# A change to a kernel

A Trainium2 kernel in raw Bass for eight cores. Each change is traced through the code before it is run; then its result is given, and at the end why.

## The inputs

The reference program's inputs, by name, type and shape, before any split over the cores:

~~~text
L0_attn_a_x: float32 [2, 2048, 256]
L0_attn_a_wq: float32 [256, 48]
L0_attn_a_wk: float32 [256, 48]
L0_attn_a_wv: float32 [256, 256]
L0_attn_a_wo: float32 [256, 256]
L0_attn_a_head_dirs: float32 [16, 3]
L0_attn_a_scale: float32 [1]
L0_attn_b_w_qkv: float32 [768, 256]
L0_attn_b_b_qkv: float32 [768]
L0_attn_b_w_out: float32 [256, 256]
L0_attn_b_b_out: float32 [256]
L0_ffn_router_w: float32 [256, 8]
L0_ffn_router_b: float32 [8]
L0_ffn_expert_w: float32 [8, 256, 256]
L0_ffn_expert_b: float32 [8, 256]
~~~

## The kernel

This version passes the check below. Parts that the changes do not touch are left out, as marked.

~~~python
from contextlib import ExitStack
import numpy as np
import concourse.bass as bass
from concourse import mybir
F32 = mybir.dt.float32
BF16 = mybir.dt.bfloat16
ALU = mybir.AluOpType
ACT = mybir.ActivationFunctionType
AX = mybir.AxisListType.X
ds = bass.ds
P = 128
N_CORES = 8
B, T, C, H = 2, 2048, 256, 16
HD = C // H
KC = C // P
NT = T // P
CH = 4
NCH = NT // CH
CW = CH * P
# ... lines 20 to 22 left out
OWN_TILES = OWN // P
CHUNK_STEPS = 3
LN_EPS = 1e-5
MASKED = -1e30
BANK = 512
A_TERMS = [(0, 0), (0, 1), (0, 2), (1, 0), (1, 1), (2, 0)]
A_D = 4
A_ROWS = A_D * len(A_TERMS)
# ... lines 31 to 33 left out
RING1, RING2 = 3, 3
# ... lines 35 to 37 left out
PAIRS = NT // 2
# ... lines 39 to 42 left out
    def __init__(self, eng, sem, base=0):
        self.eng, self.sem, self.base, self.n = eng, sem, base, 0
# ... lines 45 to 48 left out
def hybrid_kernel(nc, io):
    with ExitStack() as whole:
        def sb(name, shape, dt=F32, ctx=whole):
            return ctx.enter_context(nc.sbuf_tensor(name, shape, dt))
        def ps(name, shape, dt=F32, ctx=whole):
            return ctx.enter_context(nc.psum_tensor(name, shape, dt))
        VO = sb("VO", [P, H, NT, HD])
# ... lines 56 to 58 left out
        X = sb("X", [P, NT, C])
        own_out = X[:, CH:CH + OWN_TILES, :]
        parts_a = {s: nc.dram_tensor(f"parts_a_{s}", [H, len(A_TERMS), A_D, T], BF16).ap() for s in "qk"}
        parts_b = {s: nc.dram_tensor(f"parts_b_{s}", [H, 3, HD, T], BF16).ap() for s in "qk"}
# ... lines 63 to 77 left out
        def normalise_tile(out, tile):
            return nc.vector.tensor_scalar(out, X[:, ds(tile, 1), :].rearrange("p a n -> p (a n)"),
                                           MEAN[:, ds(tile, 1)], RS[:, ds(tile, 1)], ALU.subtract, ALU.mult)
        def rstd_stage(name):
            with ExitStack() as ctx:
                rooted = ctx.enter_context(nc.semaphore(name + "_rooted"))
                with nc.Block() as block:
                    @block.scalar
                    def _(act):
                        nc.scalar.activation(RS[:], RS[:], ACT.Sqrt).then_inc(rooted, 1)
                    @block.vector
                    def _(dve):
                        dve.wait_ge(rooted, 1)
                        nc.vector.reciprocal(RS[:], RS[:])
        def buffers_a(ctx):
            q1 = [sb(f"aa_q1_{i}", [P, T], BF16, ctx=ctx) for i in range(2)]
            k1 = [sb(f"aa_k1_{i}", [P, T], BF16, ctx=ctx) for i in range(2)]
            q2 = [sb(f"aa_q2_{i}", [P, T], BF16, ctx=ctx) for i in range(2)]
            k2 = [sb(f"aa_k2_{i}", [P, T], BF16, ctx=ctx) for i in range(2)]
            vst = [sb(f"aa_vst{i}", [P, NT, 32], ctx=ctx) for i in range(2)]
            upper = sb("aa_upper", [P, BANK], ctx=ctx)
            identb = sb("aa_identb", [P, P], BF16, ctx=ctx)
            mparts = sb("aa_mparts", [P, P], BF16, ctx=ctx)
# ... lines 101 to 109 stand in the diff
                st = stats_scratch("pa", ctx)
                wqk = sb("pa_wqk", [P, KC, 112], ctx=ctx)
                wv = sb("pa_wv", [P, KC, C], ctx=ctx)
                spread = sb("pa_spread", [112, P], ctx=ctx)
                qscale = sb("pa_qscale", [P, 1], ctx=ctx)
                xn = sb("pa_xn", [P, CH, C], ctx=ctx)
                xnT = [sb(f"pa_xnT{i}", [P, KC, CW], ctx=ctx) for i in range(2)]
# ... lines 117 to 133 stand in the diff
                    def _(sp):
                        def load_rows(c):
                            sp.dma_start(X[:, c * CH:(c + 1) * CH, :],
                                         io["x"][c * CW:(c + 1) * CW].rearrange("(t p) c -> p t c", p=P)).then_inc(x_in[c], 16)
# ... lines 138 to 146 left out
                        sp.dma_start(own[:], io["own"]).then_inc(later_in, 16)
                        sp.dma_start(wo[:], io["wo"].rearrange("(k p) n -> p k n", p=P)).then_inc(later_in, 16)
                        sp.wait_ge(cleared, 1)
                        sp.dma_start(upper[:, BANK - P:], io["masks"][0]).then_inc(later_in, 16)
                        n_store = 2 * len(A_TERMS)
                        def store(c, which):
# ... lines 153 to 174 stand in the diff
                        for v in vst:
                            link(nc.gpsimd.memset(v[:], 0.0))
                            nc.gpsimd.memset(v[:, :, HD], 1.0)
                        nc.gpsimd.memset(mparts[:].bitcast(mybir.dt.uint32), 0)
                        nc.gpsimd.memset(zeros[:], 0.0)
                        nc.gpsimd.memset(rsum[:], 0.0)
                        pool.wait_ge(ident_in, 16)
                        nc.gpsimd.tensor_copy(identb[:], identf[:])
                    @block.vector
                    def _(dve):
# ... lines 185 to 187 left out
                        def normalise(n):
                            dve.wait_ge(rooted, n + 1)
                            scales = RS[:, ds(n * CH, CH)]
                            nc.vector.reciprocal(scales, scales).then_inc(scales_ready, 1)
                            dve.wait_ge(scales_ready, n + 1)
# ... lines 193 to 198 stand in the diff
                        for n in range(NCH):
                            if n + 1 < NCH:
# ... lines 201 to 216 stand in the diff
                            act.wait_ge(stat_steps, (n + 1) * CHUNK_STEPS)
                            scales = RS[:, ds(n * CH, CH)]
                            nc.scalar.activation(scales, scales, ACT.Sqrt).then_inc(rooted, 1)
                        def copy_turned(n, par):
                            act.wait_ge(transposed, n + 1)
                            nc.scalar.activation(xnT[par][:], psT[:], ACT.Copy).then_inc(xnT_ready, 1)
# ... lines 223 to 225 left out
                        root(1)
                        for n in range(NCH):
                            if n + 1 < NCH:
# ... lines 229 to 242 stand in the diff
                            pe.wait_ge(xnT_ready, n)
                            for t in range(CH):
                                pe.wait_ge(normed, n * CH + (t + 1))
# ... lines 246 to 251 stand in the diff
                        for n in range(NCH):
                            tokens = xnT[n % 2]
                            pe.wait_ge(xnT_ready, n + 1)
                            pe.wait_ge(q_taken, n)
                            for k in range(KC):
                                last = nc.tensor.matmul(psQ[0:112, :], wqk[:, k, :], tokens[:, k, :], start=(k == 0), stop=(k == KC - 1))
                            last.then_inc(q_ready, 1)
# ... lines 259 to 265 stand in the diff
                                for k in range(KC):
# ... lines 267 to 272 stand in the diff
            m0 = max(0, -(-(first_tile - strip) // CH))
            if m0 >= CH:
                return None
            moving = weights.rearrange("p (m j n) -> p m j n", j=CH, n=P)[:, m0:, strip, :]
# ... lines 277 to 283 stand in the diff
            first_unit = {i: n for n, (i, _, _) in reversed(list(enumerate(units2)))}
            last_unit = {i: n for n, (i, _, _) in enumerate(units2)}
            pt_bufs = 4
# ... lines 287 to 297 stand in the diff
                mrow = sb("aa_mrow", [3 * NT, P], BF16, ctx=ctx)
                u = sb("aa_u", [P, BANK], ctx=ctx)
                ps1 = [ps(f"aa_ps1_{i}", [P, BANK], ctx=ctx) for i in range(RING1)]
                ps2 = [ps(f"aa_ps2_{i}", [P, BANK], ctx=ctx) for i in range(RING2)]
                acc = ps("aa_acc", [P, BANK], ctx=ctx)
                psT = ps("aa_psT", [P, CH, P], ctx=ctx)
                psM = psT[:, 0, :].bitcast(BF16)[:, 0:P]
# ... lines 305 to 311 stand in the diff
                m_turned, m_row, m_in = sem("m_turned"), sem("m_row"), sem("m_in")
                v_copied, acc_copied = sem("v_copied"), sem("acc_copied")
                u_turned, normalised = sem("u_turned"), sem("normalised")
                summed, max_steps = sem("summed"), sem("max_steps")
                max_links, split_links = CH, 5
                def all_steps(eng, step):
                    for head in range(H):
                        step(head, head % 2, head // 2)
                def at_first(s):
                    return s == 0
                def has_head(s, n):
                    return s + n < H
# ... lines 324 to 338 stand in the diff
                        load(2, q1[0], k1[0], 0, in1[0])
                        load_max(0, 0)
                        def step(s, par, half):
                            if has_head(s, 3):
                                sp.wait_ge(ready1, n1 * (s + 2))
                                load(s + 3, q1[1 - par], k1[1 - par], 0, in1[1 - par])
                            if has_head(s, 1):
                                load_max(s + 1, 1 - par)
                            if has_head(s, 2):
                                sp.wait_ge(ready2, n2 * (s + 1))
                                load(s + 2, q2[par], k2[par], SIDE2, in2[par])
                        all_steps(sp, step)
                    @block.vector
                    def _(dve):
                        link = Linked(dve, exchanged)
                        def own_chunk_first(chunk, kept):
# ... lines 355 to 357 left out
                            for c in range(1, NCH):
                                mine = own[:, c:c + 1]
# ... lines 360 to 366 left out
                        def normalise(head):
                            dve.wait_ge(u_turned, head + 1)
                            nc.vector.reciprocal(rsum[:], u_view[:, :, :, HD]).then_inc(summed, 1)
                            dve.wait_ge(summed, head + 1)
                            nc.vector.tensor_tensor(head_out(head), u_view[:, :, :, 0:HD],
# ... lines 372 to 386 stand in the diff
                                steps(nc.vector.tensor_tensor(pmax[:, 0, CH * c:], pmax[:, 0, CH * c:], pmax[:, c, CH * c:], ALU.max))
                            dve.wait_ge(split, head * split_links)
                            steps(nc.vector.tensor_scalar(negmax[:], pmax[:, 0, :], -1.0, None, ALU.mult))
                        for head in range(H):
                            maxima(head)
# ... lines 392 to 396 left out
                        own_chunk_first(out_of(slice(0, H - 1)), kept_out[:, 0:H - 1, :])
                        normalise(H - 1)
                        dve.wait_ge(normalised, H)
                        own_chunk_first(out_of(slice(H - 1, H)), kept_out[:, H - 1:H, :])
                    @block.gpsimd
                    def _(pool):
# ... lines 403 to 409 left out
                        def copy_values(head, par):
                            src = VO[:, ds(head, 1), :, :].rearrange("p a t d -> p (a t) d")
                            nc.gpsimd.tensor_copy(vst[par][:, :, 0:HD], src).then_inc(v_copied, 1)
                        def split_max(head):
                            pool.wait_ge(max_steps, head * max_links + max_links)
                            pool.wait_ge(m_turned, head)
                            high, mid, low = (mparts[:, i * NT:(i + 1) * NT] for i in range(3))
# ... lines 417 to 424 left out
                        def step(s, par, half):
# ... lines 426 to 435 left out
                    def _(act):
                        def copy_acc(head):
                            act.wait_ge(pv_done, head * NT + NT)
                            act.wait_ge(u_turned, head)
                            nc.scalar.activation(u[:], acc[:], ACT.Copy).then_inc(acc_copied, 1)
                        def copy_max_row(head):
                            act.wait_ge(m_turned, head + 1)
                            act.wait_ge(m_in, head * 16)
                            nc.scalar.activation(mrow[:], psM[0:3 * NT, :], ACT.Copy).then_inc(m_row, 1)
                        copy_max_row(0)
                        def step(s, par, half):
                            for n, (i, c0, c1) in enumerate(units2):
# ... lines 448 to 454 left out
                                base = c1 - BANK
                                nc.scalar.activation(pt[i % pt_bufs][:, c0:c1], ps2[(s * n2 + n) % RING2][:, c0 - base:],
                                                     ACT.Exp).then_inc(exped, 1)
                        all_steps(act, step)
                        copy_acc(H - 1)
                    @block.tensor
                    def _(pe):
# ... lines 462 to 468 stand in the diff
                            nc.tensor.matmul(ps1[number % RING1][:, 0:c1 - c0], q1[head % 2][rows, i * P:(i + 1) * P], k1[head % 2][rows, c0:c1],
                                             start=True, stop=True).then_inc(ready1, 1)
                        def scores2(head, par, n, rows):
                            i, c0, c1 = units2[n]
                            number = head * n2 + n
                            if number >= RING2:
                                pe.wait_ge(exped, number - RING2 + 1)
                            nc.tensor.matmul(ps2[number % RING2][:, c0 - (c1 - BANK):], k2[par][rows, i * P:(i + 1) * P], q2[par][rows, c0:c1],
                                             start=True, stop=True).then_inc(ready2, 1)
                        def product(head, par, i):
# ... lines 479 to 484 left out
                            for j in range(CH):
                                mm = times_values(acc, j, vst[par][:, i, :], pt[i % pt_bufs][:], i, (i == 0, i == NT - CH + j))
# ... lines 487 to 492 left out
                                last = nc.tensor.transpose(psT[:, m, :], u[:, m * P:(m + 1) * P], identf[:])
                            last.then_inc(u_turned, 1)
                        def turn_max(head):
# ... lines 496 to 502 stand in the diff
                            scores1(number, whole)
                        def step(s, par, half):
                            pe.wait_ge(in2[par], half * 32 + 32)
                            pe.wait_ge(m_in, s * 16 + 16)
                            n, columns = min(ahead1 + s * n1, H * n1), 0
                            for m, (i, c0, c1) in enumerate(units2):
                                columns += c1 - c0
                                share = min(ahead1 + s * n1 + n1 * columns // sum(b - a for _, a, b in units2), H * n1)
                                scores2(s, par, m, half2 if n < H * n1 else whole)
# ... lines 512 to 536 left out
        def out_project_stage(name, w_name, b_name, load_next, n_chunks, w_early=None):
            with ExitStack() as ctx:
                def sem(n):
                    return ctx.enter_context(nc.semaphore(f"{name}_{n}"))
# ... lines 541 to 551 left out
                with nc.Block() as block:
                    @block.sync
                    def _(sp):
# ... lines 555 to 559 left out
                    if by_head:
                        @block.scalar
                        def _(act):
# ... lines 563 to 570 left out
                    def _(pe):
# ... lines 572 to 599 left out
                    def _(dve):
# ... lines 601 to 606 left out
                        def back(c):
# ... lines 608 to 612 left out
                            nc.vector.tensor_tensor(x_chunk, psY[c % 2][:], x_chunk, ALU.add).then_inc(added, 1)
# ... lines 614 to 622 left out
        def ffn_weights(name, ctx):
# ... lines 624 to 628 left out
            w_in = ctx.enter_context(nc.semaphore(f"{name}_w_in"))
            def load(sp):
                for k in range(KC):
                    sp.dma_start(ew[:, k, :, :], io["expert_w"][:, k * P:(k + 1) * P, :].rearrange("e p d -> p e d")).then_inc(w_in, 16)
                sp.dma_start(eb[:], io["expert_b"]).then_inc(w_in, 16)
                sp.dma_start(rw[:], io["router_w"].rearrange("(k p) n -> p k n", p=P)).then_inc(w_in, 16)
                sp.dma_start(rb[:], io["router_b"]).then_inc(w_in, 16)
                sp.dma_start(countdown[:], io["countdown"]).then_inc(w_in, 16)
            return (ew, eb, rw, rb, countdown, w_in), load
        def ffn_stage(name, weights, n_chunks, stats_after, load_next=None):
            ew, eb, rw, rb, countdown, w_in = weights
            HALF = NE // 2
            with ExitStack() as ctx:
                def sem(n):
                    return ctx.enter_context(nc.semaphore(f"{name}_{n}"))
# ... lines 644 to 671 left out
                with nc.Block() as block:
                    if load_next is not None:
                        @block.sync
                        def _(sp):
                            load_next(sp)
                    @block.scalar
                    def _(act):
                        def copy_turned(n, par):
                            act.wait_ge(turned, n + 1)
                            nc.scalar.activation(xnT[par][:], psT[:], ACT.Copy).then_inc(xnT_ready, 1)
                        def chunk(n, par, more):
# ... lines 683 to 685 left out
                            nc.scalar.activation(gateT[:], psG, ACT.Copy).then_inc(gateT_ready, 1)
# ... lines 687 to 692 left out
                    def _(pe):
# ... lines 694 to 700 left out
                        def expert_unit(n, par, u):
                            t, half = u // 2, u % 2
# ... lines 703 to 736 left out
                    def _(dve):
# ... lines 738 to 742 left out
                        def route(n):
# ... lines 744 to 747 left out
                            nc.vector.tensor_tensor(logit[:], logit[:], over_experts(top[:]), ALU.subtract).then_inc(shifted, 1)
# ... lines 749 to 759 left out
                        def chunk(n, more):
                            route(n)
                            link = Linked(dve, x_steps, n * x_links)
                            for u in range(units):
                                t, half = u // 2, u % 2
# ... lines 765 to 781 left out
        def project_b_weights(ctx):
            w = sb("pb_w", [P, KC, 3 * C], ctx=ctx)
            bias = sb("pb_bias", [P, 3 * C], ctx=ctx)
            w_in = ctx.enter_context(nc.semaphore("pb_w_in"))
            def load(sp):
                sp.dma_start(w[:], io["w_qkv"].rearrange("(k p) n -> p k n", p=P)).then_inc(w_in, 16)
                sp.dma_start(bias[:], io["b_qkv"]).then_inc(w_in, 16)
            return (w, bias, w_in), load
        def buffers_b(ctx):
# ... lines 791 to 795 left out
            vst = sb("ab_vst", [P, NT, 32], ctx=ctx)
            first_in = ctx.enter_context(nc.semaphore("ab_first_in"))
# ... lines 798 to 801 left out
        def load_q_stack(engine, q, head, cols, done):
            row = 0
            for part, terms in Q_RUNS:
                src = parts_b["q"][head:head + 1, part, :, cols].broadcast_to([terms, HD, cols.stop - cols.start])
                engine.dma_start(q[row:row + terms * HD, cols], src).then_inc(done, 16)
                row += terms * HD
        def load_k_stack(engine, k, head, cols, done):
            row = 0
            for terms in K_RUNS:
                src = parts_b["k"][head:head + 1, 0:terms, :, cols].rearrange("a e d t -> (a e d) t")
                engine.dma_start(k[row:row + terms * HD, cols], src).then_inc(done, 16)
                row += terms * HD
        def ffn_and_project_b_stage(ffn, proj, stacks_b):
            q0, k0, two, minus_one, per_right, vst, first_in = stacks_b
            ew, eb, rw, rb, countdown, f_in = ffn
            w, bias, w_in = proj
            PAIRS_E, HB = NE // 2, 2 * C // P
# ... lines 819 to 824 left out
            with ExitStack() as ctx:
                def sem(n):
                    return ctx.enter_context(nc.semaphore(f"fp_{n}"))
# ... lines 828 to 842 left out
                rest = sb("pb_rest", [P, HB, CW], ctx=ctx)
                part = [sb(f"pb_part{i}", [P, HB, CW], BF16, ctx=ctx) for i in range(3)]
# ... lines 845 to 858 left out
                high, mid, low, stored = sem("high"), sem("mid"), sem("low"), sem("stored")
                cleared = sem("cleared")
# ... lines 861 to 876 left out
                with nc.Block() as block:
                    @block.sync
                    def _(sp):
                        for r in range(NCH):
                            if r == NCH - 1:
                                sp.wait_ge(stored, r * n_stores * 16)
                                sp.wait_ge(cleared, 2)
                                most = slice(0, r * CW)
                                load_q_stack(sp, q0, 0, most, first_in)
                                load_k_stack(sp, k0, 0, most, first_in)
                            for i, made in enumerate((high, mid, low)):
                                for blk in range(HB):
                                    sp.wait_ge(made, HB * r + blk + 1)
                                    heads = (blk % 2) * (H // 2)
                                    dst = parts_b["qk"[2 * blk // HB]][heads:heads + H // 2, i, :, ds(r * CW, CW)]
                                    sp.dma_start(dst, part[i][:, blk, :]).then_inc(stored, 16)
                        sp.wait_ge(stored, NCH * n_stores * 16)
                        load_q_stack(sp, q0, 0, slice((NCH - 1) * CW, T), first_in)
                    @block.gpsimd
                    def _(pool):
# ... lines 897 to 901 left out
                        for r in range(NCH):
                            for blk in range(HB):
                                pool.wait_ge(mid, HB * r + blk + 1)
                                pool.wait_ge(stored, r * (n_stores * 16))
                                nc.gpsimd.tensor_tensor(part[2][:, blk, :], rest[:, blk, :], part[1][:, blk, :],
                                                        ALU.subtract).then_inc(low, 1)
                    @block.scalar
                    def _(act):
                        def copy_turned_f(n):
                            act.wait_ge(turnedF, n + 1)
                            nc.scalar.activation(xnTF[n % 2][:], psT[:], ACT.Copy).then_inc(xnTF_ready, 1)
                        def copy_turned_b(m):
                            act.wait_ge(turnedB, m + 1)
                            nc.scalar.activation(xnTB[:], psT[:], ACT.Copy).then_inc(xnTB_ready, 1)
# ... lines 916 to 927 left out
                        def high_part(r, blk):
                            this = r * W_UNITS + R_AT + blk
                            act.wait_ge(w_ready, this + 1)
                            act.wait_ge(stored, r * (n_stores * 16))
                            nc.scalar.activation(part[0][:, blk, :], psW[this % RING_W][:], ACT.Copy).then_inc(high, 1)
                        def mid_part(r, blk):
                            act.wait_ge(w_taken, r * W_UNITS + R_AT + blk + 1)
                            nc.scalar.activation(part[1][:, blk, :], rest[:, blk, :], ACT.Copy).then_inc(mid, 1)
                        copy_turned_f(0)
                        for n in range(NCH + 2):
# ... lines 938 to 959 left out
                            if n < NCH:
                                act.wait_ge(gates_turned, n + 1)
                                nc.scalar.activation(gateT[:], psG, ACT.Copy).then_inc(gateT_ready, 1)
# ... lines 963 to 969 left out
                        act.wait_ge(stored, NCH * n_stores * 16)
                        load_k_stack(act, k0, 0, slice((NCH - 1) * CW, T), first_in)
                    @block.tensor
                    def _(pe):
# ... lines 974 to 1090 left out
                    def _(dve):
# ... lines 1092 to 1104 left out
                        def shift_logits(n):
# ... lines 1106 to 1109 left out
                            nc.vector.tensor_tensor(logit[:], logit[:], over_experts(top[:]), ALU.subtract).then_inc(shifted, 1)
# ... lines 1111 to 1137 left out
                        def take_qk(m, t):
                            this = m * W_UNITS + QK_AT + t
                            dve.wait_ge(w_ready, this + 1)
                            nc.vector.tensor_tensor(qk[m % 2][:, t, :], psW[this % RING_W][:], bias[:, 0:2 * C], ALU.add).then_inc(w_taken, 1)
# ... lines 1142 to 1149 left out
                        def take_rest(r, blk):
                            this = r * W_UNITS + R_AT + blk
                            dve.wait_ge(high, r * HB + blk + 1)
                            if r > 0:
                                dve.wait_ge(low, (r - 1) * HB + blk + 1)
                            nc.vector.tensor_tensor(rest[:, blk, :], psW[this % RING_W][:], part[0][:, blk, :],
                                                    ALU.subtract).then_inc(w_taken, 1)
                        def sum_squares(m):
                            dve.wait_ge(unit_ready, 2 * m)
                            for j, group in enumerate(square_groups(m)):
                                dve.wait_ge(squared, m + j + 1)
                                tiles = square[:, group, :].rearrange("p t (h d) -> p (t h) d", d=HD)
                                nc.vector.tensor_reduce(norm[:, group.start * 2 * H:group.stop * 2 * H], tiles, AX, ALU.add).then_inc(summed, 1)
# ... lines 1163 to 1241 left out
        def attention_b_stage(stacks_b):
# ... lines 1243 to 1246 left out
            q0, k0, two, minus_one, per_right, vst, first_in = stacks_b
# ... lines 1248 to 1257 left out
            with ExitStack() as ctx:
                def sem(name):
                    return ctx.enter_context(nc.semaphore("ab_" + name))
# ... lines 1261 to 1266 left out
                rsum = sb("ab_rsum", [P, OWN_TILES], ctx=ctx)
# ... lines 1268 to 1276 left out
                cleared, stacks_in = sem("cleared"), [first_in, sem("stacks_in1")]
# ... lines 1278 to 1287 left out
                def number(head, kind, n):
# ... lines 1289 to 1298 left out
                with nc.Block() as block:
                    @block.sync
                    def _(sp):
                        def load(head):
                            load_q_stack(sp, qs[head % 2], head, slice(0, T), stacks_in[head % 2])
                            load_k_stack(sp, ks[head % 2], head, slice(0, T), stacks_in[head % 2])
                        sp.wait_ge(cleared, 2)
                        load(1)
                        for h in range(2, H):
                            sp.wait_ge(c_ready, number(h - 1, "cosines", 0))
                            load(h)
                    @block.tensor
                    def _(pe):
                        def unit(head, kind, n):
# ... lines 1313 to 1315 left out
                            for a in range(2):
# ... lines 1317 to 1320 left out
                                cols = ds(q0 + a * BANK, BANK)
# ... lines 1322 to 1378 left out
                    def _(dve):
                        def clip_cosines(head, p):
                            if head > 0:
                                dve.wait_ge(pv_done, (head - 1) * PAIRS + p + 1)
                            for n in range(p * per_pair, (p + 1) * per_pair):
                                dve.wait_ge(c_ready, number(head, "cosines", n) + 1)
# ... lines 1385 to 1387 left out
                        def pair_signs(head, p):
                            dve.wait_ge(c_taken, number(head, "cosines", (p + 1) * per_pair))
                            nc.vector.tensor_scalar(neg[:, 2 * p:2 * p + 2, :], f[:, 2 * p:2 * p + 2, :], 0.0, ONE8,
                                                    ALU.is_lt, ALU.mult).then_inc(neg_ready, 2)
                        def tangents(head, p):
                            dve.wait_ge(rooted, head * PAIRS + p + 1)
                            for n in range(p * per_pair, (p + 1) * per_pair):
                                dve.wait_ge(c_ready, number(head, "numerators", n) + 1)
# ... lines 1396 to 1398 left out
                        def half_angles(head, run):
# ... lines 1400 to 1402 left out
                            nc.vector.scalar_tensor_tensor(tiles, neg[:, first:last + 1, :], float(np.pi) / 2 / ONE8, tiles,
                                                           ALU.mult, ALU.subtract).then_inc(halved, 1)
# ... lines 1405 to 1447 left out
                    def _(pool):
# ... lines 1449 to 1451 left out
                        for h in range(1, H):
                            for k, (c0, c1) in enumerate(squares):
                                pool.wait_ge(neg_ready, h * NT + 2 * min(k + 1, PAIRS))
                                cols = flat(0, NT - 1)[:, c0:c1]
# ... lines 1456 to 1544 left out
    for half in (0, 64):
# ... lines 1546 to 1552 left out
    row, col = np.indices((P, P))
    upper = np.where(col > row, MASKED, 0.0).astype(f)
# ... lines 1555 to 1568 left out
        own = np.zeros((P, NCH), np.int32)
# ... lines 1570 to 1585 left out
~~~

## The check

Each version is built for the chip and then run in the instruction-level simulator with its race detector on. The run must end, and the outputs must be finite and agree with the reference within bounds. A version can fail by a data race, a semaphore race, a deadlock, NaN or inf, wrong values, a read of memory that it has not written, or a refusal by the build. The simulator fills memory that was never written with NaN and refuses most reads of bytes that still belong to an earlier tile.

## Change 1, to the kernel above

~~~diff
--- before.py
+++ after.py
@@ -101,9 +101,18 @@
             zeros = sb("aa_zeros", [P, NT], ctx=ctx)
             rsum = sb("aa_rsum", [P, CH, CH], ctx=ctx)
             own = sb("aa_own", [P, NCH], mybir.dt.int32, ctx=ctx)
-            return q1, k1, q2, k2, vst, upper, identb, mparts, zeros, rsum, own
+            pmax = sb("aa_pmax", [P, CH, NT], ctx=ctx)
+            ready1, taken1 = ctx.enter_context(nc.semaphore("aa_ready1")), ctx.enter_context(nc.semaphore("aa_taken1"))
+            return q1, k1, q2, k2, vst, upper, identb, mparts, zeros, rsum, own, pmax, ready1, taken1
+        UNITS1 = [(i, c, min(c + BANK, (i + 1) * P)) for i in range(NT) for c in range(0, (i + 1) * P, BANK)]
+        N_EARLY = sum(i < NT - CH for i, _, _ in UNITS1)
+        def row_maximum(scores, i, c0, c1, upper, pmax):
+            most = pmax[:, c0 // BANK, i:i + 1]
+            if c1 == (i + 1) * P:
+                return nc.vector.tensor_tensor_reduce(scores, scores, upper[:, BANK - (c1 - c0):], 1.0, 2 * MASKED, ALU.add, ALU.max, most)
+            return nc.vector.tensor_reduce(most, scores, AX, ALU.max)
         def project_a_stage(buffers, wo):
-            q1, k1, q2, k2, vst, upper, identb, mparts, zeros, rsum, own = buffers
+            q1, k1, q2, k2, vst, upper, identb, mparts, zeros, rsum, own, pmax, ready1, taken1 = buffers
             with ExitStack() as ctx:
                 def sem(name):
                     return ctx.enter_context(nc.semaphore("pa_" + name))
@@ -117,17 +126,21 @@
                 qk3 = sb("pa_qk3", [112, CW], ctx=ctx)
                 z = sb("pa_z", [P, CW], ctx=ctx)
                 rest = sb("pa_rest", [P, CW], ctx=ctx)
-                part = [sb(f"pa_part{i}", [P, CW], BF16, ctx=ctx) for i in range(3)]
+                part = [[sb(f"pa_part{i}_{g}", [P, CW], BF16, ctx=ctx) for i in range(3)] for g in range(2)]
                 psT = ps("pa_psT", [P, KC, CW], ctx=ctx)
                 psV = ps("pa_psV", [P, CH, C], ctx=ctx)
                 psQ = ps("pa_psQ", [P, CW], ctx=ctx)
                 psZ = ps("pa_psZ", [P, CW], ctx=ctx)
+                psS = [ps(f"pa_psS{i}", [P, BANK], ctx=ctx) for i in range(2)]
+                first_in = sem("first_in")
+                rows_of = [[n for n, (i, _, _) in enumerate(UNITS1) if i // CH == c] for c in range(NCH - 1)]
                 x_in = [sem(f"x_in{c}") for c in range(NCH)]
                 ident_in, weights_in, later_in = sem("ident_in"), sem("weights_in"), sem("later_in")
                 stat_steps, rooted, scales_ready = sem("stat_steps"), sem("rooted"), sem("scales_ready")
                 normed, transposed, xnT_ready = sem("normed"), sem("transposed"), sem("xnT_ready")
                 v_ready, v_taken, q_ready, q_taken = sem("v_ready"), sem("v_taken"), sem("q_ready"), sem("q_taken")
-                z_ready, z_taken, split, stored = sem("z_ready"), sem("z_taken"), sem("split"), sem("stored")
+                z_ready, z_taken, split = sem("z_ready"), sem("z_taken"), sem("split")
+                stored = [sem(f"stored{c}") for c in range(NCH)]
                 cleared = sem("cleared")
                 with nc.Block() as block:
                     @block.sync
@@ -153,22 +166,34 @@
                             for s, half in (("q", 0), ("k", 1)):
                                 for j, terms in enumerate(A_TERMS):
                                     if terms[half] == which:
-                                        src = part[which][64 * half:64 * half + 64, :]
-                                        sp.dma_start(parts_a[s][0:H, j, :, ds(c * CW, CW)], src).then_inc(stored, 16)
+                                        src = part[c % 2][which][64 * half:64 * half + 64, :]
+                                        sp.dma_start(parts_a[s][0:H, j, :, ds(c * CW, CW)], src).then_inc(stored[c], 16)
+                        def load_first_head(c):
+                            cols = ds(c * CW, CW)
+                            for side, dst in (("q", q1[0]), ("k", k1[0])):
+                                src = parts_a[side][0:1, :, :, cols].rearrange("a e r t -> (a e r) t")
+                                sp.dma_start(dst[0:A_ROWS, cols], src).then_inc(first_in, 16)
+                        sp.wait_ge(cleared, 3)
                         for c in range(0, NCH):
                             sp.wait_ge(z_taken, c * 3 + 2)
                             store(c, 0)
+                            if c > 0:
+                                sp.wait_ge(stored[c - 1], n_store * 16)
+                                load_first_head(c - 1)
                             sp.wait_ge(z_taken, c * 3 + 3)
                             store(c, 1)
                             sp.wait_ge(split, c * 3 + 3)
                             store(c, 2)
-                        sp.wait_ge(stored, NCH * n_store * 16)
+                        for c in range(NCH):
+                            sp.wait_ge(stored[c], n_store * 16)
                         sp.wait_ge(later_in, 48)
                     @block.gpsimd
                     def _(pool):
                         link = Linked(pool, cleared)
                         link(nc.gpsimd.memset(upper[:], 0.0))
-                        for stack in q1 + k1 + q2:
+                        for stack in (q1[0], k1[0]):
+                            link(nc.gpsimd.memset(stack[:].bitcast(mybir.dt.uint32), 0))
+                        for stack in (q1[1], k1[1], q2[0], q2[1]):
                             nc.gpsimd.memset(stack[:].bitcast(mybir.dt.uint32), 0)
                         for stack in k2:
                             nc.gpsimd.memset(stack[:], 1.0)
@@ -193,6 +218,12 @@
                             dve.wait_ge(transposed, n)
                             for t in range(CH):
                                 normalise_tile(xn[:, t, :], n * CH + t).then_inc(normed, 1)
+                        def maxima(c):
+                            dve.wait_ge(later_in, 48)
+                            for n in rows_of[c]:
+                                dve.wait_ge(ready1, n + 1)
+                                i, c0, c1 = UNITS1[n]
+                                row_maximum(psS[n % 2][:, 0:c1 - c0], i, c0, c1, upper, pmax).then_inc(taken1, 1)
                         statistics(0)
                         normalise(0)
                         statistics(1)
@@ -201,16 +232,20 @@
                                 normalise(n + 1)
                             dve.wait_ge(q_ready, n + 1)
                             nc.vector.tensor_copy(qk3[:], psQ[0:112, :]).then_inc(q_taken, 1)
+                            high, mid, low = part[n % 2]
+                            dve.wait_ge(z_taken, n * 3 + 2)
+                            nc.vector.tensor_tensor(rest[:], z[:], high[:], ALU.subtract).then_inc(split, 1)
                             dve.wait_ge(v_ready, n + 1)
                             for t in range(CH):
                                 dst = VO[:, :, n * CH + t, :]
                                 nc.vector.tensor_copy(dst, psV[:, t, :].rearrange("p (h d) -> p h d", h=H)).then_inc(v_taken, 1)
+                            dve.wait_ge(z_taken, n * 3 + 3)
+                            nc.vector.tensor_tensor(low[:], rest[:], mid[:], ALU.subtract).then_inc(split, 2)
                             if n + 2 < NCH:
                                 statistics(n + 2)
-                            dve.wait_ge(z_taken, n * 3 + 2)
-                            nc.vector.tensor_tensor(rest[:], z[:], part[0][:], ALU.subtract).then_inc(split, 1)
-                            dve.wait_ge(z_taken, n * 3 + 3)
-                            nc.vector.tensor_tensor(part[2][:], rest[:], part[1][:], ALU.subtract).then_inc(split, 2)
+                            if n >= 2:
+                                maxima(n - 2)
+                        maxima(NCH - 2)
                     @block.scalar
                     def _(act):
                         def root(n):
@@ -229,14 +264,18 @@
                                 act.wait_ge(v_ready, n)
                                 copy_turned(n + 1, (n + 1) % 2)
                             act.wait_ge(z_ready, n + 1)
-                            act.wait_ge(stored, n * (2 * len(A_TERMS) * 16))
+                            if n >= 1:
+                                act.wait_ge(split, n * 3 - 2)
                             nc.scalar.activation(z[:], psZ[:], ACT.Copy, scale=qscale[:]).then_inc(z_taken, 1)
+                            high, mid, _low = part[n % 2]
                             act.wait_ge(z_taken, n * 3 + 1)
-                            nc.scalar.activation(part[0][:], z[:], ACT.Copy).then_inc(z_taken, 1)
+                            if n >= 2:
+                                act.wait_ge(stored[n - 2], 2 * len(A_TERMS) * 16)
+                            nc.scalar.activation(high[:], z[:], ACT.Copy).then_inc(z_taken, 1)
+                            act.wait_ge(split, n * 3 + 1)
+                            nc.scalar.activation(mid[:], rest[:], ACT.Copy).then_inc(z_taken, 1)
                             if n + 2 < NCH:
                                 root(n + 2)
-                            act.wait_ge(split, n * 3 + 1)
-                            nc.scalar.activation(part[1][:], rest[:], ACT.Copy).then_inc(z_taken, 1)
                     @block.tensor
                     def _(pe):
                         def turn(n):
@@ -246,6 +285,14 @@
                                 for k in range(KC):
                                     last = nc.tensor.transpose(psT[:, k, t * P:(t + 1) * P], xn[:, t, k * P:(k + 1) * P], identf[:])
                             last.then_inc(transposed, 1)
+                        def scores(c):
+                            pe.wait_ge(first_in, 32 * (c + 1))
+                            for n in rows_of[c]:
+                                if n >= 2:
+                                    pe.wait_ge(taken1, n - 1)
+                                i, c0, c1 = UNITS1[n]
+                                nc.tensor.matmul(psS[n % 2][:, 0:c1 - c0], q1[0][:, i * P:(i + 1) * P], k1[0][:, c0:c1],
+                                                 start=True, stop=True).then_inc(ready1, 1)
                         pe.wait_ge(ident_in, 16)
                         turn(0)
                         pe.wait_ge(weights_in, 64)
@@ -259,7 +306,8 @@
                             if n + 1 < NCH:
                                 turn(n + 1)
                             pe.wait_ge(q_taken, n + 1)
-                            pe.wait_ge(z_taken, n * 3)
+                            if n >= 1:
+                                pe.wait_ge(z_taken, n * 3 - 2)
                             nc.tensor.matmul(psZ[:], spread[:], qk3[:], start=True, stop=True).then_inc(z_ready, 1)
                             pe.wait_ge(v_taken, n * CH)
                             for t in range(CH):
@@ -267,6 +315,9 @@
                                     last = nc.tensor.matmul(psV[:, t, :], tokens[:, k, t * P:(t + 1) * P], wv[:, k, :],
                                                             start=(k == 0), stop=(k == KC - 1))
                             last.then_inc(v_ready, 1)
+                            if n >= 2:
+                                scores(n - 2)
+                        scores(NCH - 2)
         def head_out(head):
             return VO[:, ds(head, 1), :, :].rearrange("p a (m j) d -> p (a m) j d", j=CH)
         def times_values(acc, strip, values, weights, first_tile, stop):
@@ -277,7 +328,7 @@
             return nc.tensor.matmul(acc[32 * strip:32 * strip + 32, m0 * P:BANK], values, moving,
                                     start=stop[0], stop=stop[1], skip_group_check=True)
         def attention_a_stage(buffers):
-            units1 = [(i, c, min(c + BANK, (i + 1) * P)) for i in range(NT) for c in range(0, (i + 1) * P, BANK)]
+            units1 = UNITS1
             units2 = [(i, max(i * P, c), c + BANK) for i in range(NT) for c in range(0, T, BANK) if c + BANK > i * P]
             n1, n2 = len(units1), len(units2)
             ahead1 = n1 + n1 // 2
@@ -287,11 +338,10 @@
             with ExitStack() as ctx:
                 def sem(name):
                     return ctx.enter_context(nc.semaphore("aa_" + name))
-                q1, k1, q2, k2, vst, upper, identb, mparts, zeros, rsum, own = buffers
+                q1, k1, q2, k2, vst, upper, identb, mparts, zeros, rsum, own, pmax, ready1, taken1 = buffers
                 kept_rows = sb("aa_kept_rows", [P, CH * C], ctx=ctx)
                 kept_out = sb("aa_kept_out", [P, H, CH * HD], ctx=ctx)
                 pt = [sb(f"aa_pt{i}", [P, T], ctx=ctx) for i in range(pt_bufs)]
-                pmax = sb("aa_pmax", [P, CH, NT], ctx=ctx)
                 negmax = sb("aa_negmax", [P, NT], ctx=ctx)
                 mrest = sb("aa_mrest", [P, NT], ctx=ctx)
                 word = sb("aa_word", [P, 1], ctx=ctx)
@@ -305,7 +355,6 @@
                 u_view = psT[:].rearrange("p m (j e) -> p m j e", j=CH)
                 causal, exchanged = sem("causal"), sem("exchanged")
                 in1, in2 = [sem("in1_0"), sem("in1_1")], [sem("in2_0"), sem("in2_1")]
-                ready1, taken1 = sem("ready1"), sem("taken1")
                 ready2, exped = sem("ready2"), sem("exped")
                 pv_done = sem("pv_done")
                 split = sem("split")
@@ -324,15 +373,15 @@
                 with nc.Block() as block:
                     @block.sync
                     def _(sp):
-                        def load(head, q, k, row, done):
+                        def load(head, q, k, row, done, cols=slice(0, T)):
                             for side, dst in (("q", q), ("k", k)):
-                                src = parts_a[side][ds(head, 1)].rearrange("a e r t -> (a e r) t")
-                                sp.dma_start(dst[row:row + A_ROWS, :], src).then_inc(done, 16)
+                                src = parts_a[side][head:head + 1, :, :, cols].rearrange("a e r t -> (a e r) t")
+                                sp.dma_start(dst[row:row + A_ROWS, cols], src).then_inc(done, 16)
                         def load_max(head, par):
                             sp.wait_ge(m_row, head + 1)
                             sp.dma_start(q2[par][SIDE2 + A_ROWS:SIDE2 + A_K, :].rearrange("a (t n) -> a t n", n=P), mrow[:]).then_inc(m_in, 16)
-                        for g in range(2):
-                            load(g, q1[g], k1[g], 0, in1[g])
+                        load(0, q1[0], k1[0], 0, in1[0], slice((NCH - 1) * CW, T))
+                        load(1, q1[1], k1[1], 0, in1[1])
                         for g in range(2):
                             load(g, q2[g], k2[g], SIDE2, in2[g])
                         sp.wait_ge(ready1, n1)
@@ -372,15 +421,11 @@
                                                     rsum[:].unsqueeze(3).broadcast_to([P, CH, CH, HD]),
                                                     ALU.mult).then_inc(normalised, 1)
                         def maxima(head):
-                            for n, (i, c0, c1) in enumerate(units1):
+                            for n in range(N_EARLY if head == 0 else 0, n1):
+                                i, c0, c1 = units1[n]
                                 dve.wait_ge(ready1, head * n1 + (n + 1))
-                                scores, most = ps1[(head * n1 + n) % RING1][:, 0:c1 - c0], pmax[:, c0 // BANK, i:i + 1]
-                                if c1 == (i + 1) * P:
-                                    step = nc.vector.tensor_tensor_reduce(scores, scores, upper[:, BANK - (c1 - c0):],
-                                                                          1.0, 2 * MASKED, ALU.add, ALU.max, most)
-                                else:
-                                    step = nc.vector.tensor_reduce(most, scores, AX, ALU.max)
-                                step.then_inc(taken1, 1)
+                                scores = ps1[(head * n1 + n) % RING1][:, 0:c1 - c0]
+                                row_maximum(scores, i, c0, c1, upper, pmax).then_inc(taken1, 1)
                             dve.wait_ge(taken1, head * n1 + n1)
                             steps = Linked(dve, max_steps, head * max_links)
                             for c in range(1, CH):
@@ -462,7 +507,7 @@
                         def scores1(number, rows):
                             head, n = divmod(number, n1)
                             i, c0, c1 = units1[n]
-                            if n == 0:
+                            if n == 0 or number == N_EARLY:
                                 pe.wait_ge(in1[head % 2], head // 2 * 32 + 32)
                             if number >= RING1:
                                 pe.wait_ge(taken1, number - RING1 + 1)
@@ -496,7 +541,7 @@
                             pe.wait_ge(split, head * split_links + split_links)
                             nc.tensor.transpose(psM, mparts[:], identb[:]).then_inc(m_turned, 1)
                         half1, half2, whole = slice(0, HALF_ROWS), slice(SIDE2, SIDE2 + HALF_ROWS), slice(0, P)
-                        for number in range(n1 + NT // 2):
+                        for number in range(N_EARLY, n1 + NT // 2):
                             scores1(number, whole)
                         turn_max(0)
                         for number in range(n1 + NT // 2, ahead1):
~~~

### Trace

1. The hunks, in order.
   - buffers_a gains pmax [128,4,16], ready1 and taken1. UNITS1 and the body of row_maximum move outward, and N_EARLY is new.
   - pa_part becomes two sets of three. psS adds two PSUM banks. first_in is new, and stored becomes one semaphore per chunk.
   - sp: store uses part[c % 2], load_first_head is added, and there is a wait cleared >= 3.
   - pool: q1[0] and k1[0] memsets are linked.
   - dve: maxima(c) is added, and rest and low are moved earlier.
   - act: waits on split and stored[n-2] replace the wait on the single stored.
   - pe: scores(c) is added, and the psZ wait becomes z_taken >= 3n-2.
   - attention A: units1 is aliased, local pmax, ready1 and taken1 are removed, and head 0 loads only its last chunk. maxima and scores1 for head 0 start at N_EARLY.

2. Counts. Tile i has ceil((i+1)/4) units, so n1 = 4*(1+2+3+4) = 40 and N_EARLY = 4*(1+2+3) = 24. rows_of is 0..3, 4..11 and 12..23. These are contiguous, so the counts ready1 >= n+1 agree with issue order.

3. PSUM. psT holds 2*512 fp32 (2 banks), psV 4*256 (2 banks), psQ 1, psZ 1 and psS 2, eight in all. The Trainium skill's PSUM page gives eight banks of 2 KiB, so it fits exactly. Each score output is at most 512 wide, one bank.

4. Could psS be overwritten while DVE reads it? Unit n uses slot n%2. For n >= 2, PE waits taken1 >= n-1, the increment of unit n-2. Unit 4 waits 3, which means unit 2 is finished; unit 23 waits 22. DVE waits ready1 >= n+1. Closed. The in-place diagonal add happens before taken1 rises.

5. z, rest and part.
   - ACT writes z of chunk n after split >= 3n-2. For n=1 this is 1, DVE's rest of chunk 0; for n=3 it is 7, the rest of chunk 2. ACT's own high read of z came earlier, and that rest waited for z_taken to show it finished.
   - rest of chunk n is overwritten after low of n-1, which waited z_taken >= 3n, so mid has finished reading.
   - high waits stored[n-2] >= 192: 12 DMAs of 16. store issues one per side and term, 6 terms and 2 sides, so 192 is full. mid and low follow high through split and z_taken.
   - psZ is rewritten after z_taken >= 3n-2, the z copy of n-1.
   All close.

6. Does anything wait in a cycle? On DVE, iteration 0 runs rest, V copies, low, statistics(2). ACT runs z, high, mid, root(2). Iteration 1's normalise(2) waits rooted 3, which ACT supplies after mid 0. In iteration 2, PE issues Z and V before scores(0); DVE reaches maxima(0) after low, which needs z_taken 9, and ACT supplies that without scores. scores(0) needs first_in, issued by SP in trip c=1. At the end PE runs scores(1), scores(2) and DVE maxima(1), maxima(2). No cycle appears.

7. Who writes the bytes of q1[0] and k1[0] before PE reads all 128 rows? Pool zeroes them as links 2 and 3 of cleared, and SP waits cleared >= 3 before its DMAs. Rows 0..23 of each column range then come from load_first_head after `sp.wait_ge(stored[c - 1], n_store * 16)`, so the DRAM source is complete. Closed for the source.

8. Does PE's wait on first_in show that a particular chunk has landed? load_first_head issues two DMAs with 16 each, all on the one semaphore. PE does `pe.wait_ge(first_in, 32 * (c + 1))`: 32, 64, 96. The count 32 means chunk 0 only if chunk 1's loads cannot yet have incremented.
   - SP issues load 0 in trip c=1, after stored[0].
   - SP issues load 1 in trip c=2, after z_taken >= 8 and stored[1] >= 192.
   - z_taken 8 is ACT's high copy of chunk 2, which needs z_ready >= 3. PE raises that in iteration 2 before V and before scores(0).
   So SP may issue load 1 before PE has passed the wait for 32. SP itself never waits on first_in.

9. Could stored[1] imply that load 0 has landed? Some stores of chunk 1 are issued behind load 0 on the same SP queue. The Trainium skill's DMA page states that completion is not FIFO per issuing engine, and that two DMAs in flight on one semaphore can pass a wait before the earlier has fully landed. The stores and loads have different outer dimensions and may use different sets of engines: a load has A_ROWS = 24 destination rows, a store 64 source rows. Waiting on stored[1] is therefore no proof for load 0. With load 0's second DMA outstanding, its first 16 plus increments of load 1 can make 32.

10. The same for chunk 1: load 2 is issued after z_taken >= 11, hence z_ready 4, raised by PE in iteration 3 after scores(0) but before scores(1). Load 0 is ordered by then, but load 1 and load 2 may both be in flight when PE waits for 64. Only the wait for 96 needs every increment. The printed code elsewhere separates such cases: x_in is per chunk, in1 and in2 are per parity with reuse gated by ready1 or ready2, and stored is made per chunk here because store(c, 0) precedes the wait on stored[c-1].

11. Attention A carry-over. ready1 and taken1 enter at 24. scores1 starts at number 24, waits in1[0] >= 32 through `number == N_EARLY`, and waits taken1 >= 22, already met. maxima for head 0 covers 24..39 and then waits taken1 >= 40. pmax entries for i < 12 come from stage A under the same tensor, and unwritten ones with i < CH*c are not read by the fold. load 0 writes columns 1536..2047; the earlier columns came from the three first loads. Consistent.

12. upper is read by DVE after later_in >= 48, the total SP also waits for. The SBUF growth is 3 KiB for part and 256 bytes for pmax in stage A; the total cannot be formed from the printed lines.

13. Weighing: arithmetic, banks, reuse and progress hold. The single weak place is first_in, where the waits for 32 and 64 can be met by increments of different loads with nothing ordering them. That structure is there on every schedule, even if the loads usually land in time. The forecast is a semaphore race reported on first_in; a data race on q1[0] and k1[0] would be its consequence.

Verdict before the run: it fails with a semaphore race (chance of passing: 14 in 100).

### Result

The version failed with a semaphore race.

~~~text
SemaphoreRace: SP (I-107) increments semaphore 103:pa_first_in from 32 to 48 and is not ordered after PE (I-513)'s wait for it >= 32, which can be met by SP (I-89) (incremented it to 16), SP (I-90) (incremented it to 32) and also by SP (I-90) (incremented it to 32) and this update: on hardware the wait may pass after either.
~~~

## Trying a fix

Steps 8 to 10 found this fault: SP's I-89 and I-90 raise `pa_first_in` to 16 and 32, and the next load's update from 32 to 48 is unordered against PE I-513's wait. Each chunk's pair of loads needs its own semaphore.

~~~diff
--- before.py
+++ after.py
@@ -133,5 +133,5 @@
                 psZ = ps("pa_psZ", [P, CW], ctx=ctx)
                 psS = [ps(f"pa_psS{i}", [P, BANK], ctx=ctx) for i in range(2)]
-                first_in = sem("first_in")
+                first_in = [sem(f"first_in{c}") for c in range(NCH - 1)]
                 rows_of = [[n for n, (i, _, _) in enumerate(UNITS1) if i // CH == c] for c in range(NCH - 1)]
                 x_in = [sem(f"x_in{c}") for c in range(NCH)]
@@ -173,5 +173,5 @@
                             for side, dst in (("q", q1[0]), ("k", k1[0])):
                                 src = parts_a[side][0:1, :, :, cols].rearrange("a e r t -> (a e r) t")
-                                sp.dma_start(dst[0:A_ROWS, cols], src).then_inc(first_in, 16)
+                                sp.dma_start(dst[0:A_ROWS, cols], src).then_inc(first_in[c], 16)
                         sp.wait_ge(cleared, 3)
                         for c in range(0, NCH):
@@ -287,5 +287,5 @@
                             last.then_inc(transposed, 1)
                         def scores(c):
-                            pe.wait_ge(first_in, 32 * (c + 1))
+                            pe.wait_ge(first_in[c], 32)
                             for n in rows_of[c]:
                                 if n >= 2:
~~~

Each of the three semaphores receives exactly two increments of 16, so 32 means that both loads of that chunk have landed, and no later load can add to it. PE passes the waits in chunk order, so earlier columns are covered too. SP waits on none of them, so no cycle appears. Two more semaphores are needed. A fault hidden behind the first report remains possible, but banks, counts and buffer reuse in the printed lines hold. Chance of passing: 88 in 100.

The patched version passed the check.

The patched version passed, in the simulator and not on a chip. The patch cures the fault: 32 on `first_in[c]` can come only from that chunk's two loads. The run tests the three edits together and does not show that chunk 1's wait alone was faulty. No overlap is given up, since SP gains no wait; the price is two more semaphores. The printed lines show no other place to mend.

## Why change 1 failed

The rule is that a wait for a partial count proves the DMAs it counts only if every other increment is ordered after the wait or after the increments that the wait counted. Here load 1's increments were, for the checker, ordered after neither. The Trainium skill's DMA page says that two DMAs in flight on one semaphore can pass a wait early. Before the change, head 0 was loaded whole, by one pair on `in1[0]`, and the next pair on it waited for `ready1`.

Harm on a chip is not settled. `stored[1]` includes stores queued behind load 0. If these use all 16 engines, as the page's divisor rule suggests for 64 source rows and H = 16, their strongly ordered increments land after load 0's writes, its semaphore increments included, and load 1, issued after `stored[1]` is full, could then not meet the wait early. The checker does not credit that for load 0's increments.

The trace in hindsight. The forecast of a semaphore race was right. Step 8 gave one half: one semaphore, and no order from PE's wait to the next load. Its "only if chunk 1's loads cannot yet have incremented" is too strict, since increments ordered after load 0's own would be safe as well. The other half, that load 1 is not ordered after load 0's increments either, is in the message, which lets I-90 and I-107 meet the wait without I-89. The message confirms the wait for 32; the wait for 64 has the same form but was not reported, and the patched version splits it too. False by step 9's own rule is step 10's "Load 0 is ordered by then": with one load of chunk 0 outstanding, the other and one of chunk 1 can meet the wait for 32. Step 9's "no proof for load 0" rested on a guess about engine sets: the divisor rule gives 12 engines for the 24-row load and likely 16 for the stores, which would include those 12, so its "therefore" does not follow for the chip; the message shows only that the checker takes `stored[1]` as no order for load 0's increments. The passing run bears out step 6's "No cycle appears", for the simulator only, and shows that the SBUF total which step 12 left open was accepted.

To carry over. When a change loads data in chunks on one counting semaphore, check for each partial threshold whether the next chunk's DMAs can be issued before the consumer has passed its wait and also before the counted increments are known to have landed. If both can happen, there is a race.
